# A change to a kernel

A Trainium2 kernel in raw Bass. Each change is traced through the code before it is run; then its result is given, and at the end why.

## The inputs

From the reference program:

~~~python
kernel_name = 'mk_adaln_attn_ffn_d1_seqx_r4_13d50c'
~~~

The reference program's inputs, by name, type and shape:

~~~text
x: float32 [2, 1024, 256]
cond_1024: float32 [2, 256]
mask_SxS_bk0: bool [1024, 1024]
L0_cond_score_w: float32 [256, 1]
L0_cond_score_b: float32 [1]
L0_attn_rms_w: float32 [256]
L0_attn_in_proj: float32 [256, 1024]
L0_attn_conv_w: float32 [512, 4]
L0_attn_conv_b: float32 [512]
L0_attn_x_proj: float32 [512, 48]
L0_attn_dt_w: float32 [16, 512]
L0_attn_dt_b: float32 [512]
L0_attn_A_log: float32 [512, 16]
L0_attn_D: float32 [512]
L0_attn_out_proj: float32 [512, 256]
L0_cond2_Wq: float32 [256, 256]
L0_cond2_Wk: float32 [256, 256]
L0_cond2_Wv: float32 [256, 256]
L0_cond2_Wt: float32 [256, 256]
L0_cond2_Wo: float32 [256, 256]
L0_ffn_w1_w: float32 [1024, 256]
L0_ffn_w1_s: float32 [1024]
L0_ffn_w2_w: float32 [1024, 256]
L0_ffn_w2_s: float32 [1024]
L0_ffn_h1_w: float32 [1024, 1024]
L0_ffn_h1_s: float32 [1024]
L0_ffn_h2_w: float32 [1024, 1024]
L0_ffn_h2_s: float32 [1024]
L0_ffn_w3_w: float32 [256, 1024]
L0_ffn_w3_s: float32 [256]
~~~

## The kernel

This version passes the check below. Parts that the changes do not touch are left out, as marked.

~~~python
import numpy as np
import concourse.bass as bass
from concourse import mybir
from concourse.alu_op_type import AluOpType as ALU
from contextlib import ExitStack
F32 = mybir.dt.float32
BF16 = mybir.dt.bfloat16
U8 = mybir.dt.uint8
I32 = mybir.dt.int32
ACT = mybir.ActivationFunctionType
AX = mybir.AxisListType
P = 128
B, S, DM = 2, 1024, 256
DI, NS, DR, KC = 512, 16, 16, 4
# ... lines 15 to 17 left out
CT = DI // P
T = 512
NT = T // P
HALVES = S // T
NCH = B * HALVES
NG = B * S // P
GB = S // P
KH = HID // P
FLT_MAX = float(np.finfo(np.float32).max)
EPS = 1e-5
VEC = {}
_at = 0
for _name, _n in (("rms_w", KD), ("conv_w", CT * KC), ("conv_b", CT), ("dt_b", CT), ("A_log", CT * NS), ("D", CT),
                  ("score_w", KD), ("cond", KD * B), ("score_b", 1), ("w1_s", KH), ("w2_s", KH), ("h1_s", KH),
                  ("h2_s", KH), ("w3_s", KD)):
    VEC[_name] = (_at, _at + _n)
    _at += _n
NVEC = _at
BROWS = 2
BSLOTS = 3
RING = 4
PIECES = NS // BROWS
ATT = [6, 8, 7, 9, 11, 13, 14, 16, 17, 19, 21, 23, 25, 27]
ATT1 = [28, 30]
DXS = [13, 14]
# ... lines 43 to 57 stand in the diff
    return {1: [("Y", e, 1), ("Y", e, 3)], 3: [("O", e, 0)], 5: [("O", e, 1)], turn[0]: [("R", e, 0)], turn[1]: [("R", e, 1)]}
def attention_jobs(b):
    return [("A", b, 0), ("G", b, 0), ("A", b, 1), ("G", b, 1)] + [(name, b, 0) for name in ("GT", "M", "RR", "S0", "S1", "PT", "YV", "YT", "VV", "WO")]
def all_slots():
    head = [("F", 0, 0)]
    head += [("T", 0, k) for k in range(KD)] + [("I", 0, m) for m in range(CT)] + [("V", 0, m) for m in range(HEAD_CONV, CT)]
    head += [("X", 0, 0), ("XT", 0, 0)] + [("D", 0, m) for m in range(CT)]
    beside = [[] for _ in range(2 * NCH * NS)]
    for c in range(NCH):
        at = 2 * c * NS
        if c == 0:
            for m in range(CT):
                beside[m // 2] += [("Z", 0, m)]
            beside[3] += [("TP", 0, 0)]
            beside[5] += [("U", 0, 0)]
        else:
            for h, jobs in epilogue_slots(c - 1).items():
                beside[at + h] += jobs
        if c + 1 < NCH:
            for h, jobs in prologue_slots(c + 1).items():
                beside[at + h] += jobs
    for i, job in enumerate(attention_jobs(0)):
        beside[2 * (NCH - 1) * NS + ATT[i]] += [job]
    for i, job in enumerate(attention_jobs(1)[:2]):
        beside[2 * (NCH - 1) * NS + ATT1[i]] += [job]
    tail = []
    for s, jobs in sorted(epilogue_slots(NCH - 1).items()):
# ... lines 85 to 93 left out
TILE_STEPS = ["mask"] + [f"{x}{h}" for h in range(NH) for x in ("row", "add", "max", "neg", "exp", "recip", "norm", "turn", "turn_out", "pv")]
# ... lines 95 to 104 left out
def build(nc, x, w_in, w_out, w_x, w_dt, wq, wqT, wk, wvT, wtT, woT, f1, f2, fh1, fh2, f3, mask, w1_s, w2_s, h1_s, h2_s, w3_s, vecs, consts, out):
    ctx = ExitStack()
    with ctx:
        def sb(name, shape, dt=F32):
            return ctx.enter_context(nc.sbuf_tensor(name, shape, dt))
        def sem(name):
            return ctx.enter_context(nc.semaphore(name))
        xt = sb("xt", [P, NG, DM])
        x1T = sb("x1T", [P, KD, S])
# ... lines 114 to 120 left out
        diag = sb("diag", [P, CT * KC * P])
        diagD = sb("diagD", [P, CT, P])
        xr = sb("xr", [P, CT * (T + KC - 1)])
        par = [sb(f"par{i}", [P, 4, CT * T]) for i in range(2)]
        scanmem = sb("scanmem", [P, BSLOTS * BROWS * T + RING * CT * T])
        hc = sb("hc", [P, 2, T])
        small = sb("small", [P, 2, DI])
        yTd = sb("yTd", [P, 2, 2, DI])
        dbc = sb("dbc", [DR + 2 * NS, T])
# ... lines 130 to 140 left out
        half_b = sb("half_b", [P, CT])
        half_w = sb("half_w", [P, CT * KC])
        zero = sb("zero", [P, CT, KC - 1])
# ... lines 144 to 154 left out
        sm = sb("sm", [NH, S])
        st = sb("st", [NH, 5])
        negm = sb("negm", [NH, S])
        ff = sb("ff", [P, 4, KH, B])
        w3_row = sb("w3_row", [B, DM])
        flag = sb("flag", [P, 2])
        flag_i = sb("flag_i", [1, 1], I32)
        gst = sb("gst", [P, 4])
        ident = con[:, 0:P]
        bm = con[:, P:P + 2 * NH].rearrange("p (k h) -> p k h", k=KD)
        def v(name):
            lo, hi = VEC[name]
            return vec[:, lo:hi]
        def xi(n):
            return par[n % 2][:, 0, :].rearrange("p (m t) -> p m t", m=CT)
        def delta(n):
            return par[n % 2][:, 1, :].rearrange("p (m t) -> p m t", m=CT)
        def dx(n):
            return par[n % 2][:, 2, :].rearrange("p (m t) -> p m t", m=CT)
        def gate(n):
            return par[n % 2][:, 3, :].rearrange("p (m t) -> p m t", m=CT)
        def xs(n):
            return par[n % 2][:, 1, 0:NT * DM].rearrange("p (i d) -> p i d", i=NT)
        def xnT(n):
            return par[n % 2 if n else 1][:, 1, NT * DM:NT * DM + KD * T].rearrange("p (k t) -> p k t", k=KD)
        win = wi[:, :].rearrange("p (k o) -> p k o", k=KD)
        Bb = scanmem[:, 0:BSLOTS * BROWS * T].rearrange("p (r t) -> p r t", t=T)
        hb = scanmem[:, BSLOTS * BROWS * T:].rearrange("p (r m t) -> p r m t", r=RING, m=CT)
        xr3 = xr[:, :].rearrange("p (m t) -> p m t", m=CT)
        dg = diag[:, :].rearrange("p (m k q) -> p m k q", m=CT, k=KC)
        magrow = x1T[:, 0, :]
        junk = par[1][:, 3, 0:S]
        mrow = x1T[0:NH, 1, 0:S // 4].bitcast(U8)
        wt = par[1][:, 3, S:S + KD * DM].rearrange("p (k o) -> p k o", k=KD)
        mask_w = par[1][:, 1, :].bitcast(I32)
        mask_0 = hc[:, 0, 0:S // 4].bitcast(I32)
        outs = par[1][:, 0:3:2, :].rearrange("p a (g d) -> p a g d", d=DM)
        gv = par[1][:, 0, :].rearrange("p (i o) -> p i o", i=GB)
        gadd, gsc = par[1][:, 1, 0:S], par[1][:, 1, S:2 * S]
        gpT = par[1][:, 2, 0:S].rearrange("p (i t) -> p i t", i=GB)
        gmask = par[1][:, 2, S:S + S // 4].bitcast(U8)
        gout = par[1][:, 2, S + S // 2:S + S // 2 + DM]
        gf1 = par[1][:, 3, 0:HID].rearrange("p (m t) -> p m t", m=KH)
        gf2 = par[1][:, 3, HID:2 * HID].rearrange("p (m t) -> p m t", m=KH)
        go = small[:, 0, 0:DM]
        goT = small[:, 0, DM:2 * DM].rearrange("p (k t) -> p k t", k=KD)
        gz = small[:, 1, 0:DM].rearrange("p (k t) -> p k t", k=KD)
        gf3 = small[:, 1, DM:2 * DM].rearrange("p (k t) -> p k t", k=KD)
        g_row, y_row = sm[:, 0:DM], sm[:, DM:2 * DM]
        row1, row2, row3 = sm[0:B, :], negm[0:B, :], negm[0:B, 0:DM]
        scale_rows = {"w1": yTd[0:B, 0, :, :].rearrange("p a b -> p (a b)"), "w2": yTd[0:B, 1, :, :].rearrange("p a b -> p (a b)"),
                      "h1": scanmem[0:B, KH * HID:KH * HID + HID], "h2": scanmem[0:B, KH * HID + HID:KH * HID + 2 * HID]}
        W1 = wi[:, :].rearrange("p (k o) -> p k o", k=KD)
        W2 = xr[:, 0:KD * HID].rearrange("p (k o) -> p k o", k=KD)
        W3 = diag[:, :].rearrange("p (k o) -> p k o", k=KH)
        H1 = par[0][:, :, :].rearrange("p a (b o) -> p (a b) o", b=2)
        H2 = scanmem[:, 0:KH * HID].rearrange("p (k o) -> p k o", k=KH)
        dA = ctx.enter_context(nc.psum_tensor("dA", [P, 2, T], F32))
        hT = ctx.enter_context(nc.psum_tensor("hT", [P, 2, DI], F32))
        yacc = ctx.enter_context(nc.psum_tensor("yacc", [P, 2, DI], F32))
        pp = ctx.enter_context(nc.psum_tensor("pp", [P, 2, 512], F32))
        brow = nc.dram_tensor("brow", [NCH, NS, T], F32, kind="Internal").ap()
        s_vec, s_x, s_w, s_aw, s_mrow = sem("vec_in"), [sem(f"x_in{i}") for i in range(NCH)], sem("w_in"), sem("aw_in"), sem("mrow_in")
        s_scales = sem("scales_in")
        s_ff1, s_ff2, s_ff3, s_ffh1, s_ffh2 = (sem(f"ff_in{i}") for i in range(5))
        bb_in = [sem(f"bb_in{i}") for i in range(BSLOTS)]
        brow_out = sem("brow_out")
        out_done = sem("out_done")
        job_full = sem("job_full")
        job_free = [sem("job_free0"), sem("job_free1")]
        da_ready, scan_done, bx_ready = sem("da_ready"), sem("scan_done"), sem("bx_ready")
# ... lines 226 to 231 stand in the diff
        dve_own, act_own, pool_own = sem("dve_own"), sem("act_own"), sem("pool_own")
        diag_ready, A_ready, rstd_ready, fe_ready = sem("diag_ready"), sem("A_ready"), sem("rstd_ready"), sem("fe_ready")
        aexp_ready, init_done = sem("aexp_ready"), sem("init_done")
        mx_ready, p_ready, recip_ready = sem("mx_ready"), sem("p_ready"), sem("recip_ready")
        f_silu = sem("f_silu")
        out_ready = sem("out_ready")
        mask_in, flag_row, flag_ready = sem("mask_in"), sem("flag_row"), sem("flag_ready")
        chain = sem("general_chain")
        gmask_in, gout_done = sem("general_mask_in"), sem("general_out_done")
        block = ctx.enter_context(nc.Block())
        def wait_full(eng, job):
            eng.wait_ge(job_full, INDEX[job] + 1)
        def wait_read(eng, job):
            q = INDEX[job]
            eng.wait_ge(job_free[q % 2], q // 2 + 1)
        def bank(job):
            return pp[:, INDEX[job] % 2, :]
        def freed(job):
            return job_free[INDEX[job] % 2]
        def batch_base(b):
            return b * (len(BATCH_STEPS) + GB * len(TILE_STEPS))
        def step(eng, b, name, i=None):
            if i is None:
                at = batch_base(b) + BATCH_STEPS.index(name)
# ... lines 256 to 259 left out
        class Own:
            def __init__(self, eng, s):
                self.eng, self.s, self.n = eng, s, 0
            def mark(self, ins):
                ins.then_inc(self.s, 1)
                self.n += 1
                return self.n
            def after(self, n=None):
                self.eng.wait_ge(self.s, self.n if n is None else n)
        @block.sync
        def _(sp):
# ... lines 271 to 287 left out
            sp.dma_start(mrow, mask[0:1, :].to_broadcast([NH, S])).then_inc(s_mrow, 16)
            for n in range(NCH):
                wait_read(sp, ("X", n, 0))
                sp.dma_start(brow[n], dbc[DR:DR + NS, :]).then_inc(brow_out, 16)
                sp.wait_ge(brow_out, 16 * (n + 1))
                for j in range(PIECES):
# ... lines 294 to 297 left out
                    src = brow[n:n + 1, j * BROWS:(j + 1) * BROWS, :].to_broadcast([P, BROWS, T])
                    sp.dma_start(Bb[:, slot * BROWS:(slot + 1) * BROWS, :], src).then_inc(bb_in[slot], 16)
            wait_full(sp, ("Z", NCH - 1, 3))
# ... lines 301 to 303 left out
            wait_full(sp, ("O", NCH - 2, 1))
            sp.dma_start(H1, fh1.rearrange("(k p) o -> p k o", p=P)).then_inc(s_ffh1, 16)
            sp.wait_ge(hT_ready, NCH * NS * NT)
            for name, w in (("h1", h1_s), ("h2", h2_s)):
                sp.dma_start(scale_rows[name], w.to_broadcast([B, HID])).then_inc(s_scales, 16)
            wait_full(sp, ("Y", NCH - 1, 3))
# ... lines 310 to 313 left out
            sp.wait_ge(red_done, 2 * NCH * NS)
            sp.dma_start(mask_0, mask[0:1, :].bitcast(I32).to_broadcast([P, S // 4])).then_inc(mask_in, 16)
# ... lines 316 to 332 left out
        def _(pe):
# ... lines 334 to 358 left out
                    last = nc.tensor.transpose(o[:, i * P:(i + 1) * P], xs(n)[:, i, k * P:(k + 1) * P], ident)
                return last
            def in_proj(n, o, col):
                wait_read(pe, ("T", n, 1))
                for k in range(KD):
                    last = mm(o, win[:, k, col:col + P], xnT(n)[:, k, :], start=k == 0, stop=k == KD - 1)
                return last
            def job_I(job, o):
                _, n, m = job
                if n == 0 and m == 0:
                    wait_read(pe, ("T", n, 0))
                    pe.wait_ge(s_w, 48)
                return in_proj(n, o, m * P)
            def job_Z(job, o):
                _, n, m = job
                return in_proj(n, o, DI + m * P)
            def job_V(job, o):
                _, n, m = job
                wait_read(pe, ("I", n, m))
                pe.wait_ge(halo_ready, n + 1)
                if n == 0 and m == own_conv(0):
                    pe.wait_ge(diag_ready, CT * KC + CT)
                for k in range(KC):
                    last = mm(o, dg[:, m, k, :], xr3[:, m, k:k + T], start=k == 0, stop=k == KC - 1)
                return last
# ... lines 384 to 390 stand in the diff
                _, n, _ = job
                wait_read(pe, ("X", n, 0))
                w = DR + 2 * NS
                for i in range(NT):
                    last = nc.tensor.transpose(o[:, i * w:(i + 1) * w], dbc[:, i * P:(i + 1) * P], ident[0:w, 0:w])
                return last
            def job_D(job, o):
                _, n, m = job
                wait_read(pe, ("X", n, 0))
                return mm(o, wdt[:, m * P:(m + 1) * P], dbc[0:DR, :], start=True, stop=True)
            def skip(o, e, i, m, first):
                mm(o[:, m * P:(m + 1) * P], diagD[:, m, :], xi(e)[:, m, i * P:(i + 1) * P], start=first, stop=False, skip_group_check=True)
            def add_turned(o, m, src, last):
                return mm(o[:, m * P:(m + 1) * P], src, ident, start=False, stop=last, is_transpose=True, skip_group_check=True)
            def job_Y(job, o):
                _, e, i = job
                pe.wait_ge(mac_done, 2 * (NS * (e + 1) - 1) + i // 2 + 1)
                for m in range(CT):
                    skip(o, e, i, m, m == 0)
                for m in range(CT):
                    last = add_turned(o, m, yTd[:, e % 2, i // 2, m * P:(m + 1) * P], True)
                return last
            def job_O(job, o):
                _, e, j = job
                if j:
                    for i in (1, 3):
                        wait_read(pe, ("Y", e, i))
# ... lines 418 to 420 left out
                for i in range(2):
                    t0 = (j + 2 * i) * P
                    for m in range(CT):
                        last = mm(o[:, i * DM:(i + 1) * DM], dx(e)[:, m, t0:t0 + P], wo[:, m, :], start=m == 0, stop=m == CT - 1)
# ... lines 425 to 433 left out
            def job_A(job, o):
# ... lines 435 to 439 left out
                for i in range(NT):
                    for k in range(KD):
                        t0 = h * T + i * P
# ... lines 443 to 548 left out
            jobs = dict(F=job_F, TP=job_TP, U=job_U, T=job_T, I=job_I, Z=job_Z, V=job_V, X=job_X, XT=job_XT, D=job_D, Y=job_Y,
# ... lines 550 to 568 left out
            def reduce(n, i):
# ... lines 570 to 581 left out
                last.then_inc(red_done, 1)
# ... lines 583 to 595 left out
            for c in range(NCH):
# ... lines 597 to 610 left out
            n = NCH * NS
# ... lines 612 to 690 left out
                    step(pe, b, "turn_f", t)
                    for k in range(KD):
                        last = nc.tensor.transpose(pp[:, 1, k * P:(k + 1) * P], gf3[:, k, :], ident)
                    did(last)
            pe.wait_ge(flag_ready, 1)
            with pe.If(pe.value_load(flag_i[0:1, 0:1], min_val=0, max_val=1)):
                pe.wait_ge(out_done, 16 * 2 * B)
                for b in range(B):
                    general_batch(b)
        @block.scalar
        def _(act):
            A = nc.scalar.activation
            own = Own(act, act_own)
            def exp_ln_table():
                act.preload_act_table_set("natural_log_exp_and_others")
            def ev_U(job, o):
                return A(u[:, :, :], o[:, 0:KD * B * NH].rearrange("p (k j) -> p k j", k=KD), ACT.Copy)
            def ev_T(job, o):
                _, n, k = job
                if n == 1:
                    wait_full(act, ("Z", 0, 3))
                return A(xnT(n)[:, k, :], o, ACT.Copy, scale=v("rms_w")[:, k:k + 1])
            def ev_I(job, o):
                _, n, m = job
# ... lines 715 to 720 stand in the diff
                        else:
                            wait_full(act, ("V", n - 1, 3))
                        A(xr3[:, :, 0:KC - 1], zero[:, :, :], ACT.Copy).then_inc(halo_ready, 1)
                    else:
                        wait_full(act, ("V", n - 1, 3))
                        wait_read(act, ("I", n - 1, 3))
                        wait_read(act, ("I", n - 1, 2))
                        A(xr3[:, :, 0:KC - 1], xr3[:, :, T:T + KC - 1], ACT.Copy).then_inc(halo_ready, 1)
                    act.wait_ge(halo_ready, n + 1)
                return A(xr3[:, m, KC - 1:], o, ACT.Copy)
            def ev_V(job, o):
                _, n, m = job
                if n >= 2:
                    wait_full(act, ("Y", n - 2, 3))
                    act.wait_ge(red_done, 2 * NS * (n - 1))
                if n == 0 and m == own_conv(0):
                    act.wait_ge(half_ready, 1)
                A(xi(n)[:, m, :], o, ACT.Identity, bias=half_b[:, m:m + 1], scale=0.5)
                return A(dx(n)[:, m, :], o, ACT.Tanh, bias=half_b[:, m:m + 1], scale=0.5)
            def ev_X(job, o):
                _, n, _ = job
                if n:
                    wait_full(act, ("D", n - 1, 3))
                    act.wait_ge(brow_out, 16 * n)
                return A(dbc[:, :], o[0:DR + 2 * NS, :], ACT.Copy)
            def ev_XT(job, o):
                _, n, _ = job
                if n >= 2:
                    act.wait_ge(mac_done, 2 * NS * (n - 1))
                w = DR + 2 * NS
                return A(CTs[:, n % 2, :, :], o[:, 0:NT * w].rearrange("p (i w) -> p i w", i=NT)[:, :, DR + NS:w], ACT.Copy)
            def conv_tanh(n, m):
# ... lines 753 to 758 stand in the diff
                    wait_read(act, ("Y", n - 2, 3))
                    wait_read(act, ("Y", n - 2, 1))
                    act.wait_ge(gated, 2 * (n - 1))
                A(gate(n)[:, m, :], o, ACT.Tanh, scale=0.5).then_inc(tanh_ready, 1)
                return None
            def ev_D(job, o):
                _, n, m = job
                if m == 0:
                    if n:
                        wait_full(act, ("Z", n, 3))
                    if n >= 2:
                        wait_full(act, ("O", n - 2, 1))
                A(delta(n)[:, m, :], o, ACT.Abs, bias=v("dt_b")[:, m:m + 1])
                return A(dx(n)[:, m, :], o, ACT.Relu, bias=v("dt_b")[:, m:m + 1])
            def softplus(n, m):
                wait_read(act, ("D", n, m))
                own.mark(A(delta(n)[:, m, :], delta(n)[:, m, :], ACT.Exp, scale=-1.0))
                own.after()
                A(delta(n)[:, m, :], delta(n)[:, m, :], ACT.Ln, bias=1.0).then_inc(sp_ready, 1)
            def ev_R(job, o):
                _, e, j = job
                if e == HALVES:
                    wait_full(act, ("S1", 0, 0))
                if e == 0 and j == 0:
# ... lines 783 to 806 left out
            evs = dict(HT=ev_HT, U=ev_U, T=ev_T, I=ev_I, V=ev_V, X=ev_X, XT=ev_XT, Z=ev_Z, D=ev_D, R=ev_R, A=ev_A, GT=ev_GT, RR=ev_RR,
                       PT=ev_PT, YV=ev_YV, YT=ev_YT, WO=ev_WO)
            def after_job(job):
                name, n, i = job
                if name == "Z" and n and i == CT - 1:
                    exp_ln_table()
                if name == "D":
# ... lines 814 to 834 left out
            def rstd(b):
# ... lines 836 to 840 left out
                own.mark(A(lnv[:, gs], ss[:, gs], ACT.Ln, bias=eps[:, :], scale=1.0 / DM))
                own.after()
# ... lines 843 to 853 left out
            for job in HEAD:
                read(job)
                if job == ("I", 0, CT - 1):
# ... lines 857 to 863 left out
                if s == 0:
                    act.wait_ge(delta_ready, CT * c + m + 1)
                if n == 0 and m == 0:
                    act.wait_ge(A_ready, 1)
                if i >= 2:
                    act.wait_ge(scan_done, i - 1)
                A(dA[:, m % 2, :], delta(c)[:, m, :], ACT.Exp, scale=Aneg[:, m * NS + s:m * NS + s + 1]).then_inc(da_ready, 1)
            def mul_step(n, i):
                c, s = n // NS, n % NS
                e = 2 * n + i // 2
                act.wait_ge(hT_ready, NT * n + i + 1)
                if e >= 2:
                    act.wait_ge(red_done, e - 1)
                A(hc[:, e % 2, :], hT[:, 0, :], ACT.Copy, scale=CTs[:, c % 2, i, s:s + 1]).then_inc(mul_done, 1)
            def carry_step(n):
                c, s = n // NS, n % NS
                if c % HALVES == 0:
                    act.wait_ge(scan_done, CT * (n + 1))
                    A(carry[:, s, :], hb[:, n % RING, :, T - 1], ACT.Copy).then_inc(carry_done, 1)
            for c in range(NCH):
                for s in range(NS):
                    n = c * NS + s
                    exp_step(n, 0)
                    exp_step(n, 1)
                    if n:
# ... lines 889 to 894 stand in the diff
                    exp_step(n, 2)
                    exp_step(n, 3)
                    if n:
                        mul_step(n - 1, 2)
# ... lines 899 to 904 stand in the diff
            n = NCH * NS
            mul_step(n - 1, 0)
            mul_step(n - 1, 2)
            for job in BESIDE[-1] + TAIL:
                read(job)
                if job[0] == "WO":
                    act.preload_act_table(ACT.Silu)
                if job[0] == "WT":
                    wait_full(act, job)
                    A(ff[:, 2, :, :], bank(job)[:, 0:KH * B].rearrange("p (m b) -> p m b", b=B), ACT.Silu).then_inc(f_silu, 1)
                    act.preload_act_table(ACT.Gelu)
            def general_batch(b):
                def did(ins):
                    ins.then_inc(chain, 1)
                for j in range(GB // 2):
                    step(act, b, f"turn_x_out{j}")
                    did(A(x1T[:, :, 2 * j * P:2 * (j + 1) * P], pp[:, 0, :].rearrange("p (k t) -> p k t", k=KD), ACT.Copy))
                step(act, b, "a_out")
                did(A(a_sb[:, :, :], pp[:, 0, 0:GB * NH].rearrange("p (i h) -> p i h", i=GB), ACT.Copy))
                step(act, b, "g_out")
                did(ev_GT(None, pp[:, 0, :]))
                step(act, b, "r_out")
                did(ev_RR(None, pp[:, 0, :]))
                for j in range(2):
                    step(act, b, f"s{j}_out")
# ... lines 930 to 954 left out
        def _(pool):
            nc.gpsimd.memset(eps[:, :], EPS)
            nc.gpsimd.memset(zero[:, :, :], 0.0).then_inc(init_done, 1)
            pool.wait_ge(s_vec, 32)
            nc.gpsimd.tensor_scalar(half_b[:, :], v("conv_b"), 0.5, 1.0, ALU.mult, ALU.mult).then_inc(half_ready, 1)
            nc.gpsimd.tensor_scalar(half_w[:, :], v("conv_w"), 0.5, 1.0, ALU.mult, ALU.mult).then_inc(half_ready, 1)
            for m in range(CT):
                for k in range(KC):
                    nc.gpsimd.tensor_scalar(dg[:, m, k, :], ident, v("conv_w")[:, m * KC + k:m * KC + k + 1], 1.0, ALU.mult, ALU.mult).then_inc(diag_ready, 1)
            for m in range(CT):
                nc.gpsimd.tensor_scalar(diagD[:, m, :], ident, v("D")[:, m:m + 1], 1.0, ALU.mult, ALU.mult).then_inc(diag_ready, 1)
            pool.wait_ge(s_aw, 16 * 7)
            nc.gpsimd.tensor_scalar(wo[:, :, :], wo[:, :, :], 0.5, 1.0, ALU.mult, ALU.mult).then_inc(half_ready, 1)
            def input_step(n, pair):
                c, s = n // NS, n % NS
                piece = n // BROWS
                row = (piece % BSLOTS) * BROWS + s % BROWS
                if s % BROWS == 0 and pair == 0:
                    pool.wait_ge(bb_in[piece % BSLOTS], 16 * (piece // BSLOTS + 1))
                if s == 0:
                    pool.wait_ge(dx_ready, CT * c + 2 * (pair + 1))
                if n >= RING:
                    pool.wait_ge(hT_ready, NT * (n - RING + 1))
                    if (n - RING) // NS % HALVES == 0:
                        done = (n - RING) // NS // HALVES * NS + (n - RING) % NS + 1
# ... lines 980 to 990 stand in the diff
            own = Own(dve, dve_own)
            def conv_taps(n, m, taps):
                acc = xi(n)[:, m, :]
                for k in taps:
                    if k == 0:
                        wait_read(dve, ("I", n, m))
                        dve.wait_ge(halo_ready, n + 1)
                        if n >= 2:
                            wait_full(dve, ("Y", n - 2, 3))
                            dve.wait_ge(red_done, 2 * NS * (n - 1))
                        tap = V.tensor_scalar(acc, xr3[:, m, 0:T], half_w[:, m * KC:m * KC + 1], half_b[:, m:m + 1], ALU.mult, ALU.add)
                    else:
                        own.after()
                        tap = V.scalar_tensor_tensor(acc, xr3[:, m, k:k + T], half_w[:, m * KC + k:m * KC + k + 1], acc, ALU.mult, ALU.add)
                    if k < KC - 1:
                        own.mark(tap)
                    else:
                        tap.then_inc(conv_ready, 1)
            def conv_finish(n, m):
                dve.wait_ge(tanh0_ready, convs_done(n) - own_conv(n) + m + 1)
                V.scalar_tensor_tensor(xi(n)[:, m, :], dx(n)[:, m, :], 1.0, xi(n)[:, m, :], ALU.add, ALU.mult).then_inc(xi_ready, 1)
            def rows(c):
                if c >= 2:
                    dve.wait_ge(scan_done, NS * CT * (c - 1))
                for i in range(NT):
                    g = c * NT + i
                    last = V.tensor_scalar(xs(c)[:, i, :], xt[:, g, :], scl[:, g:g + 1], None, ALU.mult)
                last.then_inc(xs_ready, 1)
            def ev_F(job, o):
                return V.tensor_scalar(fr[:, 0, :], o[:, 0:B], v("score_b"), None, ALU.add)
            def ev_TP(job, o):
                tp = o[:, 0:KD * B].rearrange("p (m b) -> p m b", m=KD)
                return V.tensor_tensor(tpD[:, :, :, :], bm[:, :, None, :].to_broadcast([P, KD, B, NH]), tp[:, :, :, None].to_broadcast([P, KD, B, NH]), ALU.mult)
            def gate_tile(e, i, o):
                for m in (CT - 2, CT - 1):
                    wait_read(dve, ("Z", e, m))
                t0 = slice(i * P, (i + 1) * P)
                return V.tensor_tensor(dx(e)[:, :, t0], o.rearrange("p (m t) -> p m t", m=CT), gate(e)[:, :, t0], ALU.mult)
            def gate_even(e):
                for i in (0, 2):
                    dve.wait_ge(red_done, 2 * (NS * (e + 1) - 1) + i // 2 + 1)
                    gate_tile(e, i, yacc[:, i // 2, :]).then_inc(gated, 1)
            def ev_V(job, o):
                _, n, m = job
                wait_read(dve, job)
                V.scalar_tensor_tensor(xi(n)[:, m, :], dx(n)[:, m, :], 1.0, xi(n)[:, m, :], ALU.add, ALU.mult).then_inc(xi_ready, 1)
                return None
            def ev_Z(job, o):
                _, n, m = job
                dve.wait_ge(tanh_ready, CT * n + m + 1)
                return V.scalar_tensor_tensor(gate(n)[:, m, :], gate(n)[:, m, :], 1.0, o, ALU.add, ALU.mult)
            def ev_D(job, o):
                _, n, m = job
                dve.wait_ge(sp_ready, CT * n + m + 1)
                V.tensor_tensor(delta(n)[:, m, :], delta(n)[:, m, :], dx(n)[:, m, :], ALU.add).then_inc(delta_ready, 1)
                dve.wait_ge(delta_ready, CT * n + m + 1)
                V.tensor_tensor(dx(n)[:, m, :], delta(n)[:, m, :], xi(n)[:, m, :], ALU.mult).then_inc(dx_ready, 1)
# ... lines 1048 to 1050 left out
            def ev_O(job, o):
                _, e, j = job
                for i in range(2):
                    g = e * NT + j + 2 * i
                    last = V.scalar_tensor_tensor(xt[:, g, :], xt[:, g, :], keep1[:, g:g + 1], o[:, i * DM:(i + 1) * DM], ALU.mult, ALU.add)
                return last
            def ev_G(job, o):
# ... lines 1058 to 1061 left out
                return V.tensor_tensor(g_row, g_row, o[0:NH, 0:DM], ALU.add)
            def ev_M(job, o):
                return V.tensor_tensor(qD[:, :, :], o[:, 0:KD * NH].rearrange("p (m h) -> p m h", m=KD), bm, ALU.mult)
            def ev_S0(job, o):
                if job[1]:
                    wait_full(dve, ("GT", 1, 0))
                return V.tensor_tensor(sm[:, 0:512], o[0:NH, :], negm[:, 0:512], ALU.add)
            def ev_S1(job, o):
                return V.tensor_tensor(sm[:, 512:1024], o[0:NH, :], negm[:, 512:1024], ALU.add)
            def softmax(b):
                wait_read(dve, ("S1", b, 0))
                own.mark(V.reduce_max(st[:, 0:1], sm[:, 512:1024], AX.X))
                own.after()
                own.mark(V.tensor_tensor(st[:, 0:1], st[:, 0:1], st[:, 4:5], ALU.max))
                own.after()
                V.tensor_scalar(st[:, 1:2], st[:, 0:1], -1.0, None, ALU.mult).then_inc(mx_ready, 1)
                dve.wait_ge(p_ready, b + 1)
                V.reciprocal(st[:, 3:4], st[:, 2:3]).then_inc(recip_ready, 1)
            def ev_VV(job, o):
                own.mark(V.tensor_tensor(ovj[:, :, :], o[:, 0:KD * NH].rearrange("p (m h) -> p m h", m=KD), bm, ALU.mult))
                own.after()
                return V.reduce_sum(ov[:, :], ovj[:, :, :], AX.X)
            def scaled(row, name, half, o):
                cols = slice(half * 512, (half + 1) * 512)
                return V.tensor_tensor(row[:, cols], o[0:B, :], scale_rows[name][:, cols], ALU.mult)
# ... lines 1087 to 1093 left out
            def ev_WT(job, o):
                dve.wait_ge(f_silu, 1)
                w2T = o[:, KH * B:2 * KH * B].rearrange("p (m b) -> p m b", b=B)
                return V.tensor_tensor(ff[:, 0, :, :], ff[:, 2, :, :], w2T, ALU.mult)
            def ev_W3(job, o):
                return V.tensor_tensor(row3, o[0:B, 0:DM], w3_row[:, :], ALU.mult)
            def ev_FB(job, o):
                b = job[1]
                for j in range(2):
                    g = b * GB + j * NT
                    V.tensor_tensor(outs[:, b, j * NT:(j + 1) * NT, :], xt[:, g:g + NT, :], o[:, None, 0:DM].to_broadcast([P, NT, DM]), ALU.add).then_inc(out_ready, 1)
                return None
            def compare_rows():
                dve.wait_ge(mask_in, 32)
                m3 = mask_w.rearrange("p (g w) -> p g w", g=GB)
                own.mark(V.tensor_tensor(m3, m3, mask_0[:, None, :].to_broadcast([P, GB, S // 4]), ALU.bitwise_xor))
                own.after()
                V.reduce_max(flag[:, 0:1], mask_w, AX.X).then_inc(flag_row, 1)
            def ev_FL(job, o):
                own.mark(V.reduce_max(flag[0:1, 1:2], o[0:1, 0:P], AX.X))
                own.after()
                own.mark(V.tensor_scalar(flag[0:1, 1:2], flag[0:1, 1:2], 1.0, None, ALU.min))
                own.after()
                return V.tensor_copy(flag_i[:, :], flag[0:1, 1:2])
            evs = dict(F=ev_F, TP=ev_TP, V=ev_V, D=ev_D, G=ev_G, Z=ev_Z, Y=ev_Y, O=ev_O, M=ev_M, S0=ev_S0, S1=ev_S1, VV=ev_VV, W1=ev_W1, W2=ev_W2, H=ev_H, WT=ev_WT, W3=ev_W3, FB=ev_FB, FL=ev_FL)
            def read(job):
# ... lines 1120 to 1124 left out
                if job[0] == "S0":
                    wait_read(dve, job)
                    own.mark(V.reduce_max(st[:, 4:5], sm[:, 0:512], AX.X))
# ... lines 1128 to 1131 left out
            for i, g in enumerate(range(0, GB, 2)):
                if g % NT == 0:
                    dve.wait_ge(s_x[g // NT], 16)
                V.tensor_tensor_reduce(out=hb[:, 1, i, 0:DM], in0=xt[:, g, :], in1=xt[:, g, :], scale=1.0, scalar=0.0, op0=ALU.mult, op1=ALU.add,
# ... lines 1136 to 1138 left out
            own.mark(V.tensor_scalar(fr[:, 2, :], fr[:, 1, :], 1.0, None, ALU.add))
            own.after()
            own.mark(V.reciprocal(fr[:, 1, :], fr[:, 2, :]))
            own.after()
            frac = own.mark(V.tensor_scalar(fr[:, 2, :], fr[:, 1, :], float(S), 1.0, ALU.mult, ALU.max))
            def count(g, rows_, scratch):
                return V.tensor_scalar(scratch, rows_, ss[:, g:g + 1], None, ALU.is_gt, ALU.add, accum_out=cnt[:, g:g + 1])
            def kept(gs, b):
                own.mark(V.tensor_scalar(keep[:, gs], cnt[:, gs], 1.0, fr[:, 2, b:b + 1], ALU.add, ALU.is_le))
                own.after()
                V.tensor_scalar(keep1[:, gs], keep[:, gs], 1.0, None, ALU.add)
                own.mark(V.tensor_tensor(scl[:, gs], keep[:, gs], lnv[:, gs], ALU.mult))
                own.after()
# ... lines 1152 to 1154 left out
            for g in range(NT):
                if g:
                    own.after()
                own.mark(count(g, rows0, junk))
            dve.wait_ge(rstd_ready, 1)
            own.after()
            kept(slice(0, NT), 0)
            rows(0)
            for g in range(NT, GB):
                own.after()
                own.mark(count(g, rows0, junk))
            own.after()
            kept(slice(NT, GB), 0)
            dve.wait_ge(aexp_ready, 1)
            V.tensor_scalar(Aneg[:, :], Aneg[:, :], -1.0, None, ALU.mult).then_inc(A_ready, 1)
            dve.wait_ge(half_ready, 2)
            for m in range(own_conv(0)):
                conv_taps(0, m, range(KC))
            for m in range(own_conv(0)):
                conv_finish(0, m)
            for job in HEAD:
                if job[0] in ("V", "D"):
                    read(job)
            def batch1_rows(s):
                if s == 0:
                    dve.wait_ge(s_mrow, 16)
                    V.tensor_scalar(negm[:, :], mrow, -1.0, FLT_MAX, ALU.add, ALU.mult)
                    dve.wait_ge(ss_act, 12)
                    dve.wait_ge(mag_act, 2)
                if s < GB:
                    own.after()
                    own.mark(count(GB + s, magrow, junk))
                if s == GB:
                    dve.wait_ge(rstd_ready, 2)
                    own.after()
                    kept(slice(GB, 2 * GB), 1)
                    V.tensor_copy(fr[:, 3, :], cnt[:, 14:16]).then_inc(ss_dve, GB + 1)
            def scan_step(n, m):
                c, s = n // NS, n % NS
                i = n * CT + m
                dve.wait_ge(da_ready, i + 1)
                if m % 2 == 0:
                    dve.wait_ge(bx_ready, 2 * n + m // 2 + 1)
                if c % HALVES:
                    if m == 0:
                        dve.wait_ge(carry_done, c // HALVES * NS + s + 1)
                    start = carry[:, s, m:m + 1]
                else:
                    start = 0.0
                V.tensor_tensor_scan(hb[:, n % RING, m, :], dA[:, m % 2, :], hb[:, n % RING, m, :], start, ALU.mult, ALU.add).then_inc(scan_done, 1)
            def mac_step(n, i):
                c, s = n // NS, n % NS
                e = 2 * n + i // 2
                dve.wait_ge(hT_ready, NT * n + i + 1)
                dst = yTd[:, c % 2, i // 2, :]
                src, cs = hT[:, 1, :], CTs[:, c % 2, i, s:s + 1]
                if s == 0:
                    if c >= 2 and i == 1:
                        wait_full(dve, ("Y", c - 2, 3))
                    V.tensor_scalar(dst, src, cs, None, ALU.mult).then_inc(mac_done, 1)
                else:
# ... lines 1216 to 1221 stand in the diff
                    if c + 1 < NCH and h == CONV_AT["taps1"]:
                        conv_taps(c + 1, m, range(2, KC))
                    if c + 1 < NCH and h == CONV_AT["finish"]:
                        conv_finish(c + 1, m)
            for c in range(NCH):
                for s in range(NS):
                    n = c * NS + s
                    scan_step(n, 0)
                    scan_step(n, 1)
                    if n:
                        mac_step(n - 1, 1)
                    for job in to_read(2 * n):
                        read(job)
                    beside_conv(c, 2 * s)
                    scan_step(n, 2)
                    scan_step(n, 3)
                    if n:
                        mac_step(n - 1, 3)
                    if s == 0:
                        if c:
                            gate_even(c - 1)
                        if c + 1 < NCH:
                            rows(c + 1)
                    for job in to_read(2 * n + 1):
# ... lines 1246 to 1249 left out
            n = NCH * NS
            mac_step(n - 1, 1)
            mac_step(n - 1, 3)
            gate_even(NCH - 1)
            for job in BESIDE[-1] + TAIL:
                read(job)
            def general_batch(b):
# ... lines 1257 to 1260 left out
                with dve.Fori(0, GB) as t:
                    step(dve, b, "mask", t)
                    dve.wait_ge(gmask_in, (t + (b * GB + 1)) * 16)
                    did(V.tensor_scalar(gadd, gmask, -1.0, FLT_MAX, ALU.add, ALU.mult))
                    for h in range(NH):
                        step(dve, b, f"add{h}", t)
                        did(V.tensor_tensor(gsc, hT[:, :, :].rearrange("p a s -> p (a s)"), gadd, ALU.add))
                        step(dve, b, f"max{h}", t)
                        did(V.reduce_max(gst[:, 0:1], gsc, AX.X))
                        step(dve, b, f"neg{h}", t)
                        did(V.tensor_scalar(gst[:, 1:2], gst[:, 0:1], -1.0, None, ALU.mult))
# ... lines 1272 to 1274 left out
                        did(V.tensor_scalar(gsc, gsc, gst[:, 3:4], None, ALU.mult))
                    step(dve, b, "o_out", t)
                    did(V.tensor_copy(go, dA[:, 0, 0:DM]))
                    def by_row(dst, src, name, n):
                        return V.tensor_tensor(dst, src, v(name)[:, :, None].to_broadcast([P, n, P]), ALU.mult)
# ... lines 1280 to 1286 left out
                    did(V.tensor_tensor(gf1, gf1, gf2, ALU.mult))
# ... lines 1288 to 1295 left out
                    did(V.tensor_tensor(gout, x1, pp[:, 1, 0:DM], ALU.add))
# ... lines 1297 to 1301 left out
_OUT = [B, S, DM]
def layout(i):
# ... lines 1304 to 1307 left out
    cols = {
        "rms_w": i["L0_attn_rms_w"], "conv_w": i["L0_attn_conv_w"], "conv_b": i["L0_attn_conv_b"], "dt_b": i["L0_attn_dt_b"],
        "A_log": i["L0_attn_A_log"], "D": i["L0_attn_D"], "score_w": i["L0_cond_score_w"],
        "cond": np.asarray(i["cond_1024"]).T, "w1_s": i["L0_ffn_w1_s"], "w2_s": i["L0_ffn_w2_s"],
# ... lines 1312 to 1316 left out
    return [
        np.asarray(i["x"]).reshape(B * S, DM), np.asarray(i["L0_attn_in_proj"]), np.asarray(i["L0_attn_out_proj"]),
        np.asarray(i["L0_attn_x_proj"]), np.asarray(i["L0_attn_dt_w"]), np.asarray(i["L0_cond2_Wq"]),
        np.asarray(i["L0_cond2_Wq"]).T, np.asarray(i["L0_cond2_Wk"]), np.asarray(i["L0_cond2_Wv"]).T,
        np.asarray(i["L0_cond2_Wt"]).T, np.asarray(i["L0_cond2_Wo"]).T, np.asarray(i["L0_ffn_w1_w"]).T,
        np.asarray(i["L0_ffn_w2_w"]).T, np.asarray(i["L0_ffn_h1_w"]).T, np.asarray(i["L0_ffn_h2_w"]).T,
        np.asarray(i["L0_ffn_w3_w"]).T, np.asarray(i["mask_SxS_bk0"]), *(np.asarray(i[f"L0_ffn_{n}_s"]).reshape(1, -1) for n in ("w1", "w2", "h1", "h2", "w3")), np.concatenate(packed, axis=1),
        np.concatenate([eye, parts("heads", heads)], axis=1),
    ]
def kernel(**inputs):
# ... lines 1327 to 1334 left out
    out = nc.dram_tensor("out_0", [B * S, DM], F32, kind="ExternalOutput").ap()
    build(nc, *args, out)
    r = run_bass_kernel_spmd(nc, [arrays], core_ids=[0])
    return r.results[0]["out_0"].reshape(B, S, DM)
~~~

## The check

Each version is built for the chip and then run in the instruction-level simulator with its race detector on. The run must end, and the outputs must be finite and agree with the reference within bounds. A version can fail by a data race, a semaphore race, a deadlock, NaN or inf, wrong values, a read of memory that it has not written, or a refusal by the build. The simulator fills memory that was never written with NaN and refuses most reads of bytes that still belong to an earlier tile.

## Change 1, to the kernel above

~~~diff
--- before.py
+++ after.py
@@ -43,15 +43,17 @@
 HEAD_CONV = 2
 LOOP_CONV = 1
 CONV_AT = {"taps0": 6, "taps1": 7, "tanh": 8, "finish": 9}
+POOL_TILE = 1
+POOL_AT = [6, 7]
+POOL_CONV_AT = {"tanh": 16, "finish": 17}
 def own_conv(n):
     return LOOP_CONV if n else HEAD_CONV
 def convs_done(n):
     return HEAD_CONV + LOOP_CONV * n
 def prologue_slots(n):
-    slots = {4: [("I", n, 0)], 6: [("I", n, 1), ("I", n, 2)], 8: [("I", n, 3)], 10: [("V", n, 1)], 12: [("V", n, 2)],
-             14: [("V", n, 3)], 16: [("Z", n, 0), ("Z", n, 1)], 18: [("Z", n, 2), ("Z", n, 3)], 20: [("X", n, 0)],
-             22: [("XT", n, 0), ("D", n, 0)], 24: [("D", n, 1), ("D", n, 2)], 26: [("D", n, 3)]}
-    slots[2] = [("T", n, 0), ("T", n, 1)]
+    slots = {2: [("T", n, 0), ("T", n, 1)], 4: [("I", n, 0)], 6: [("I", n, 1), ("I", n, 2)], 8: [("I", n, 3)], 10: [("V", n, 2)],
+             12: [("V", n, 3)], 14: [("Z", n, 0), ("Z", n, 1)], 16: [("Z", n, 2), ("Z", n, 3)], 18: [("X", n, 0)],
+             20: [("XT", n, 0), ("D", n, 0)], 22: [("D", n, 1), ("D", n, 2)], 24: [("D", n, 3)]}
     return slots
 def epilogue_slots(e):
     turn = (18, 20) if e == NCH - 2 else (11, 13)
@@ -226,6 +228,7 @@
         hT_ready, mul_done, mac_done, red_done = sem("hT_ready"), sem("mul_done"), sem("mac_done"), sem("red_done")
         carry_done, gated = sem("carry_done"), sem("gated")
         xs_ready, halo_ready, xi_ready = sem("xs_ready"), sem("halo_ready"), sem("xi_ready")
+        pool_conv_ready, pool_tanh_ready = sem("pool_conv_ready"), sem("pool_tanh_ready")
         half_ready, conv_ready, tanh_ready, tanh0_ready = sem("half_ready"), sem("conv_ready"), sem("tanh_ready"), sem("tanh0_ready")
         sp_ready, delta_ready, dx_ready = sem("sp_ready"), sem("delta_ready"), sem("dx_ready")
         ss_dve, ss_act, mag_pe, mag_act = sem("ss_dve"), sem("ss_act"), sem("mag_pe"), sem("mag_act")
@@ -384,7 +387,7 @@
             def job_X(job, o):
                 _, n, _ = job
                 for m in range(CT):
-                    pe.wait_ge(xi_ready, n * CT + m + 1)
+                    pe.wait_ge(xi_ready, n * CT + (m + 1 if n == 0 else CT))
                     last = mm(o[0:DR + 2 * NS, :], wx[:, m, :], xi(n)[:, m, :], start=m == 0, stop=m == CT - 1)
                 return last
             def job_XT(job, o):
@@ -715,6 +718,8 @@
                 if m == 0:
                     if n:
                         act.wait_ge(conv_ready, convs_done(n - 1))
+                    if n >= 2:
+                        act.wait_ge(pool_conv_ready, n - 1)
                     if n % HALVES == 0:
                         if n == 0:
                             act.wait_ge(init_done, 1)
@@ -753,6 +758,9 @@
                 done = convs_done(n) - own_conv(n) + m + 1
                 act.wait_ge(conv_ready, done)
                 A(dx(n)[:, m, :], xi(n)[:, m, :], ACT.Tanh).then_inc(tanh0_ready, 1)
+            def pool_conv_tanh(n):
+                act.wait_ge(pool_conv_ready, n)
+                A(dx(n)[:, POOL_TILE, :], xi(n)[:, POOL_TILE, :], ACT.Tanh).then_inc(pool_tanh_ready, 1)
             def ev_Z(job, o):
                 _, n, m = job
                 if n >= 2:
@@ -889,6 +897,8 @@
                         mul_step(n - 1, 0)
                     for job in to_read(2 * n):
                         read(job)
+                    if c + 1 < NCH and 2 * s == POOL_CONV_AT["tanh"]:
+                        pool_conv_tanh(c + 1)
                     if c + 1 < NCH and 2 * s == CONV_AT["tanh"]:
                         for m in range(LOOP_CONV):
                             conv_tanh(c + 1, m)
@@ -899,6 +909,8 @@
                         carry_step(n - 1)
                     for job in to_read(2 * n + 1):
                         read(job)
+                    if c + 1 < NCH and 2 * s + 1 == POOL_CONV_AT["tanh"]:
+                        pool_conv_tanh(c + 1)
                     if c + 1 < NCH and 2 * s + 1 == CONV_AT["tanh"]:
                         for m in range(LOOP_CONV):
                             conv_tanh(c + 1, m)
@@ -980,11 +992,34 @@
                         pool.wait_ge(carry_done, done)
                 ms = slice(2 * pair, 2 * pair + 2)
                 nc.gpsimd.tensor_tensor(hb[:, n % RING, ms, :], dx(c)[:, ms, :], Bb[:, row:row + 1, :].to_broadcast([P, 2, T]), ALU.mult).then_inc(bx_ready, 1)
+            own = Own(pool, pool_own)
+            def conv_taps(n, taps):
+                m = POOL_TILE
+                acc = xi(n)[:, m, :]
+                for k in taps:
+                    if k == 0:
+                        wait_read(pool, ("I", n, m))
+                        pool.wait_ge(halo_ready, n + 1)
+                        if n >= 2:
+                            wait_full(pool, ("Y", n - 2, 3))
+                            pool.wait_ge(red_done, 2 * NS * (n - 1))
+                        tap = nc.gpsimd.tensor_scalar(acc, xr3[:, m, 0:T], half_w[:, m * KC:m * KC + 1], half_b[:, m:m + 1], ALU.mult, ALU.add)
+                    else:
+                        own.after()
+                        own.mark(nc.gpsimd.tensor_scalar(dx(n)[:, m, :], xr3[:, m, k:k + T], half_w[:, m * KC + k:m * KC + k + 1], 1.0, ALU.mult, ALU.mult))
+                        own.after()
+                        tap = nc.gpsimd.tensor_tensor(acc, acc, dx(n)[:, m, :], ALU.add)
+                    if k < KC - 1:
+                        own.mark(tap)
+                    else:
+                        tap.then_inc(pool_conv_ready, 1)
             for c in range(NCH):
                 for s in range(NS):
                     n = c * NS + s
                     input_step(n, 0)
                     input_step(n, 1)
+                    if c + 1 < NCH and s in POOL_AT:
+                        conv_taps(c + 1, range(0, 2) if s == POOL_AT[0] else range(2, KC))
         @block.vector
         def _(dve):
             V = nc.vector
@@ -1216,6 +1251,10 @@
                     dve.wait_ge(mac_done, e - 1)
                     V.scalar_tensor_tensor(dst, src, cs, dst, ALU.mult, ALU.add).then_inc(mac_done, 1)
             def beside_conv(c, h):
+                if c + 1 < NCH and h == POOL_CONV_AT["finish"]:
+                    dve.wait_ge(pool_tanh_ready, c + 1)
+                    acc = xi(c + 1)[:, POOL_TILE, :]
+                    V.scalar_tensor_tensor(acc, dx(c + 1)[:, POOL_TILE, :], 1.0, acc, ALU.add, ALU.mult).then_inc(xi_ready, 1)
                 for m in range(LOOP_CONV):
                     if c + 1 < NCH and h == CONV_AT["taps0"]:
                         conv_taps(c + 1, m, range(0, 2))
~~~

### Trace

1. The hunks in order:
 - Constants: `POOL_TILE = 1`, `POOL_AT = [6, 7]`, and `POOL_CONV_AT` with tanh at 16 and finish at 17. `prologue_slots` drops ("V", n, 1), and the later jobs move two half-steps earlier: V2 10, V3 12, Z0/Z1 14, Z2/Z3 16, X 18, XT/D0 20, D1/D2 22, D3 24.
 - Two new semaphores, `pool_conv_ready` and `pool_tanh_ready`.
 - `job_X` waits for the whole `xi_ready` count when n > 0.
 - `ev_I` gains a wait on `pool_conv_ready` for n >= 2.
 - ScalarE gains `pool_conv_tanh`, called at half-step 16.
 - GpSimd gains `conv_taps`, which writes `xi(n)[:,1]` and `dx(n)[:,1]`, reads `xr3[:,1]` and uses `pool_own`.
 - VectorE gains a finish at half-step 17.

2. Counts of `xi_ready`. For n >= 1, tile 0 is finished at 9, V2 and V3 by `ev_V`, and tile 1 at 17. That is four increments per chunk, all from VectorE. `pe.wait_ge(xi_ready, n * CT + (m + 1 if n == 0 else CT))` asks for 8 at n=1, 12 at n=2, 16 at n=3. The finish order is no longer tile order, and the full count covers that. For n=0 the order 0, 1, 2, 3 stays. Closed.

3. Counts of the new semaphores. Pool increments `pool_conv_ready` once for each of chunks 1, 2, 3. `pool_conv_tanh(n)` waits for n, and the finish waits `pool_tanh_ready` for c+1 = n. `ev_I` at n=2 waits for 1 and at n=3 for 2. Chunk 0's tile 1 belongs to VectorE (`HEAD_CONV = 2`), so n=1 needs no Pool wait. Closed.

4. Does Pool read `xr` and scalars that are in place? `wait_read(pool, ("I", n, m))` covers the body of tile 1, and `pool.wait_ge(halo_ready, n + 1)` the halo. `half_w` was written by Pool itself under `half_ready`. VectorE waits `half_ready` 2 before chunk 0's taps, and Pool's own `dx_ready` wait at s=0 comes after that, so the write is ordered. Overwriting `xr` in the next chunk is held by the `ev_I` wait. Closed.

5. Could Pool's scratch in `dx(n)[:,1]` hit `job_O` of chunk n-2, which reads the same half of `par`? O(n-2,1) is in slot 5 and I(n,1) in slot 6. PE's matmuls complete in program order, as the Trainium skill's TensorE page states. I(n,1) being full, then read by ScalarE, then waited for by Pool therefore puts O's reads first. The `xi` overwrite has the Y(n-2,3) and `red_done` waits. Closed.

6. Pool against Pool. k=0 marks 1; k=1 waits 1, marks the product 2, waits 2, marks the sum 3. At s=7, k=2 waits 3 and goes to 5, k=3 waits 5, marks 6, waits 6, and its sum goes to `pool_conv_ready`. Each read-after-write and write-after-read has a wait. Operands are fp32 in SBUF; none is in PSUM. The two pointer scalars share a dtype. Closed.

7. Deadlock? Pool at s=6 waits for I(n,1), a job of half-step 6, i.e. step 3. By then Pool has already provided inputs 0 to 6. ScalarE at half-step 16 (step 8) needs Pool's taps after input step 7. Those taps wait only on Pool's own marks and earlier chunk state. Input step 7 needs `hT_ready` of step 3. VectorE at 17 needs that tanh. No cycle.

8. The moved Z jobs: who else uses `gate(1)`? `gate(n)` is `par[n % 2][:, 3, :]`, so for n=1, tiles 0 and 1 are columns 0 to 1023 of `par[1][:,3]`. `junk = par[1][:, 3, 0:S]` with S = 1024 is exactly those columns. `batch1_rows` writes it: `if s < GB: own.after(); own.mark(count(GB + s, magrow, junk))` with GB = 8, so s = 0 to 7. `count` writes its flags to `scratch`, a full 1024 columns.

9. When does the count with s=7 run? The call is on a left-out line. The batch-1 results must exist by `rows(2)`, at c=1, s=0, so the counts are in chunk 0. The function takes a step number, and the left-out lines 1246 to 1249 follow `for job in to_read(2 * n + 1):` and must hold its `read(job)`. One call per step at the end of the step fits; then the count of s=7 ends step 7, after half-step 15.

10. Before the change, Z(1,0) and Z(1,1) stood in slot 16, the first half of step 8, after the eighth count. Now they stand in slot 14, the first half of step 7. `to_read` is left out; whether a job is read in its slot or one half-step later, the read is at 14 or 15, before the eighth count. `ev_Z` on ScalarE waits only `if n >= 2`, so no wait of its own at n=1 holds the Tanh into `gate(1)` back for the counts.

11. VectorE by hand at step 7 of chunk 0: `V.scalar_tensor_tensor(gate(n)[:, m, :], gate(n)[:, m, :], 1.0, o, ALU.add, ALU.mult)` for m=0 and m=1, then `own.after()` and the count into the same columns. `own.after()` waits for the last marked instruction, an earlier count or tap; `ev_Z` is returned to the job reader and is not seen to be marked on `dve_own`. Its completion goes to the PE through `job_free`, and VectorE takes no wait on it before the count. Two writes to one region have no completion wait between them. The VectorE page says that the pipeline drain is not a data-visibility fence. The printed code also separates consecutive counts by `own.after()`, although only `junk` is shared between them.

12. Is ScalarE's Tanh ordered with the last count? If VectorE reads the jobs in step 7, its `tanh_ready` wait puts the Tanh before the count. If the read were a further half-step later, at 16, ScalarE would have waited only for `scan_done` 32, the last scan of step 7, which precedes the count; that would be an unordered cross-engine write. Either lag leaves an unordered pair on `par[1][:,3]`.

13. Beyond the race, issue order in step 11 leaves 0/1 flags in `gate(1)` tiles 0 and 1. `gate_tile` for chunk 1 would then multiply by flags, giving finite wrong values.

14. Remaining: the Tanh at 16 may sit next to `exp_ln_table()`. The ScalarE page says the compiler back end puts a load before each activation that needs one, so that is a cost only. X, XT and D moved by two keep their own waits on `xi_ready`, `brow_out`, Z and O.

15. Forecast: the Pool convolution itself is well ordered. The fault is the Z(1,0)/Z(1,1) move into the lifetime of `junk`. The unordered writes are met during the run, before any output comparison, so a data race is expected first; wrong values are the second possibility. What stays open is the left-out call of `batch1_rows` and the lag in `to_read`.

Verdict before the run: it fails with a data race (chance of passing: 10 in 100).

### Result

The version failed with a data race.

~~~text
RaceCondition: Single-core race (core 0)
WRITE(par1) without proper synchronization with prior op WRITE(par1) which is DVE instruction #122, but this WRITE is only synchronized with DVE instructions through #118.
Prior Instruction I-7228 : DVE TensorScalarPtr wait:S[tanh_ready]>=5 out=[dt.float32@par1_set+6144:[[8192, 128], [1, 512]]] in=[dt.float32@par1_set+6144:[[8192, 128], [1, 512]], 1, dt.float32@pp_set+512:[[1024, 128], [1, 512]]] op0=AluOpType.add reverse0=False op1=AluOpType.mult reverse1=False apply_transpose=False is_tensor_scalar_addr=False is_scalar_tensor_tensor=True is_tensor_tensor_scan=False negate_second_output=False  update:S[job_free1]++1
Current Instruction I-7233 : DVE TensorScalarPtr wait:S[dve_own]>=31 out=[dt.float32@par1_set+6144:[[8192, 128], [1, 1024]], dt.float32@cnt_set+15:[[16, 128], [1, 1]]] in=[dt.float32@x1T_set:[[2048, 128], [1, 1024]], dt.float32@ss_set+15:[[16, 128], [1, 1]]] op0=AluOpType.is_gt reverse0=False op1=AluOpType.add reverse1=False apply_transpose=False is_tensor_scalar_addr=False is_scalar_tensor_tensor=False is_tensor_tensor_scan=False negate_second_output=False  update:S[dve_own]++1
~~~

## Trying a fix

Steps 8 to 11 found this: prior `tanh_ready` >= 5 is `ev_Z` for Z(1,0); the current write is the count at `cnt` column 15, waiting only `dve_own` >= 31. Z must follow that count on ScalarE too, so its printed slot returns to 16.

~~~diff
--- before.py
+++ after.py
@@ -53,6 +53,6 @@
 def prologue_slots(n):
     slots = {2: [("T", n, 0), ("T", n, 1)], 4: [("I", n, 0)], 6: [("I", n, 1), ("I", n, 2)], 8: [("I", n, 3)], 10: [("V", n, 2)],
-             12: [("V", n, 3)], 14: [("Z", n, 0), ("Z", n, 1)], 16: [("Z", n, 2), ("Z", n, 3)], 18: [("X", n, 0)],
-             20: [("XT", n, 0), ("D", n, 0)], 22: [("D", n, 1), ("D", n, 2)], 24: [("D", n, 3)]}
+             12: [("V", n, 3)], 16: [("Z", n, 0), ("Z", n, 1)], 18: [("Z", n, 2), ("Z", n, 3)], 20: [("X", n, 0)],
+             22: [("XT", n, 0), ("D", n, 0)], 24: [("D", n, 1), ("D", n, 2)], 26: [("D", n, 3)]}
     return slots
 def epilogue_slots(e):
~~~

Z, X, XT and D return to the slots of the passing version, where the gate writes did not meet the eighth count; the job order and all counts stay. The Pool convolution and the earlier V jobs remain. The risk is a second fault hidden behind the first, most likely in Pool's scratch in `dx(n)[:, 1]` for chunks 2 and 3, whose waits the trace found complete. A pass is likely. Chance of passing: 85 in 100.

The patched version passed the check.

The pass shows that the Pool convolution holds at the passing version's Z, X, XT and D slots; the patched version was not run on a chip. The patch cures the fault: by the slots, the last count again comes before the Z pair writes. The `batch1_rows` call and `to_read` are left out, so the wait that orders the count before the Tanh cannot be read from the printed lines; the pass bears it out. The patch gives up the two-half-step advance of those jobs in the prologues of chunks 1 to 3, though inside the chunk loop `junk` is counted into only beside chunk 1's prologue. Moving `junk` to columns free at that time might keep the advance.

## Why change 1 failed

The rule that decides the case is that two VectorE instructions that write the same bytes need a wait or an explicit drain between them, even though both are on one engine. It comes from the message, and the VectorE page says the pipeline drain after each op is no data-visibility fence. Before the change the Z pair stood in slot 16, so the last count likely came before it; that old order is inferred from the slots.

A chip would be harmed too: the count follows `ev_Z` on VectorE's strict FIFO queue, so its flags replace the gate values that `gate_tile` multiplies by. Not run.

The trace in hindsight. Steps 8 to 11 decided it. The message settles the doubt in step 9: the s=7 count runs after ("Z", 1, 0).

Step 4 holds: VectorE increments `dx_ready` only in `ev_D`, after its own wait for `half_ready` 2, so Pool's `dx_ready` wait at s=0 shows that its write of `half_w` is complete before its taps read it. The `halo_ready` wait at n=1 gives the same order a second time, because its ScalarE instruction waits for `conv_ready`.

Steps 9, 10 and 12 rested on the left-out `batch1_rows` call and `to_read`. The pass of the patched version agrees with steps 2 to 7 on the Pool convolution, at the later slots. Step 13's wrong values were not reached; not run.

To carry over. When a job schedule is moved earlier, list every alias of the buffers those jobs write, scratch outputs included, and check that the last scratch write is complete, by a semaphore wait, before the moved job's first write to the same bytes, or give the scratch another buffer. A wait that only puts the scratch write after the job would end the race and still destroy the job's values.
